# A change to a kernel

A Trainium2 kernel in raw Bass. Each change is traced through the code before it is run; then its result is given, and at the end why.

## The inputs

The reference program's inputs, by name, type and shape:

~~~text
L0_attn_x: float32 [8, 512, 128]
L0_attn_w_qkv: float32 [128, 3072]
L0_attn_w_out: float32 [1024, 128]
L0_attn_b_out: float32 [128]
L0_attn_ln_gamma: float32 [128]
L0_attn_ln_beta: float32 [128]
L0_ffn_gate_w: float32 [8, 128]
L0_ffn_w_up: float32 [8, 256, 128]
L0_ffn_w_down: float32 [8, 128, 256]
L0_ffn_expert_bias: float32 [8]
L1_attn_W_qkv: float32 [128, 3072]
L1_attn_b_qkv: float32 [3072]
L1_attn_W_out: float32 [1024, 128]
L1_attn_b_out: float32 [128]
L1_ffn_router_w: float32 [8, 128]
L1_ffn_wg: float32 [8, 128, 512]
L1_ffn_wu: float32 [8, 128, 512]
L1_ffn_wd: float32 [8, 512, 128]
~~~

## The kernel

This version passes the check below. Parts that the changes do not touch are left out, as marked.

~~~python
import numpy as np
import concourse.bass as bass
from concourse import mybir
from contextlib import ExitStack
P = 128
DIM = 128
BATCHES = 8
SEQ = 512
TILES_B = SEQ // P
TILES = BATCHES * TILES_B
INNER = 1024
GROUPS = INNER // P
N_GROUPS = BATCHES * GROUPS
EXPERTS = 8
TOP_K = 2
HID0 = 256
UP0 = EXPERTS * HID0
HID1 = 512
CAP = int(1.25 * BATCHES * SEQ / EXPERTS)
SLOTS = EXPERTS * CAP
SLOT_TILES = CAP // P
SLOT_ROWS = SLOTS // P
HALF_CAP = CAP // 2
LN_EPS = 1e-5
OUT_EPS = 1e-6
TOPW_EPS = 1e-6
TOP_BIT = 29
OUTSIDE = P
HEADS = (4, 2)
WIDTH = (32, 64)
WHEN = (
# ... lines 32 to 39 stand in the diff
C_BEFORE = C_IDENT + P
C_LOWER = C_BEFORE + P
C_SLOT0 = C_LOWER + EXPERTS * EXPERTS
C_SAME = C_SLOT0 + EXPERTS
C_COUNT = C_SAME + P
C_ROW = C_COUNT + P
C_EMPTY = C_ROW + 1
C_WIDTH = C_EMPTY + SLOT_ROWS
def constants():
    c = np.zeros((P, C_WIDTH), np.float32)
    c[:, C_IDENT:C_BEFORE] = np.eye(P)
    c[:, C_BEFORE:C_LOWER] = np.triu(np.ones((P, P)), 1)
    c[:, C_LOWER:C_SLOT0] = np.tril(np.ones((EXPERTS, EXPERTS)), -1).reshape(-1)
    c[:, C_SLOT0:C_SAME] = np.arange(EXPERTS) * CAP
    c[:, C_SAME:C_COUNT] = np.tile(np.eye(EXPERTS), (P // EXPERTS, P // EXPERTS))
    c[:, C_COUNT:C_ROW] = np.arange(P)
    c[:, C_ROW] = np.arange(P)
    c[:, C_EMPTY:] = np.arange(P)[:, None] + P * (np.arange(SLOT_ROWS) % SLOT_TILES)
    return c
def program_order():
    order, streams = [], []
    def stream(part, at, calls, steps, start, end):
        streams.append((part, at, calls, steps, start, end))
    def flush():
        events = []
        for i, (part, at, calls, steps, start, end) in enumerate(streams):
            t = start
            for _ in range(calls):
                events.append((t, i, part, at))
                t += (end - start) / steps
        events.sort(key=lambda e: e[:2])
        order.extend((part, *at) for _, _, part, at in events)
        streams.clear()
    def experts0(s, at, routed):
        stream("load0", (s,), 2, 2, at - 1, at + 0.9)
# ... lines 75 to 89 stand in the diff
            queue("last", (l, n), 2, 2, n)
            queue("project", (l, n), 3, 3, n)
            queue("maxima", (l, n), heads * TILES_B, heads * TILES_B, n)
            queue("rows", (l, n), 1, 1, n)
            queue("probs", (l, n), heads * TILES_B + 1, heads * TILES_B + 1, n)
            start, end = WHEN[l]["probs"]
            pair = start + (end - start) * 3 * heads / (heads * TILES_B + 1)
            stream("sums", (l, n), 1, 1, at + n + 1 + pair - 0.001, at + n + 1 + pair - 0.001)
            queue("mix", (l, n), 5, 5, n)
            if g == GROUPS - 1:
                queue("out", (l, b), 9, 12, n)
                if l == 0:
                    queue("finish", (b,), 1, 1, n)
                    queue("settle", (b,), 2, 2, n)
            if g == 0:
# ... lines 105 to 110 stand in the diff
    attention(0, at)
    experts0(1, at + N_GROUPS + OUT_OF_ATTENTION, True)
    flush()
    order.append(("experts1", 0))
    stream("fold", (), 1, 1, -GROUPS, -GROUPS)
    attention(1, 0)
    flush()
    order.append(("experts1", 1))
    return order
class Ring:
    def __init__(self, places):
        self.places = list(places)
        self.busy = set()
        self.at, self.nth, self.number, self.former, self.current = {}, {}, {}, {}, {}
    def take(self, key):
        place = next(p for p in self.places if p not in self.busy)
        self.places.remove(place)
        self.places.append(place)
        self.busy.add(place)
        self.at[key] = place
        self.number[key] = len(self.number)
        self.former[key] = self.current.get(place)
        self.nth[key] = self.nth[self.former[key]] + 1 if self.former[key] else 0
        self.current[place] = key
    def give(self, key):
        self.busy.remove(self.at[key])
class Engine:
    def __init__(self, queue):
        self.queue = queue
        self.seen = {}
    def wait_ge(self, semaphore, value):
        if self.seen.get(semaphore.name, 0) < value:
            self.queue.wait_ge(semaphore, value)
            self.seen[semaphore.name] = value
class Plan:
    def __init__(self, order):
        self.products = Ring((0, 1, 5, 2, 3))
        self.mixed, self.other = Ring((4,)), Ring((6, 7))
        self.moments, self.xn, self.xt = Ring(range(3)), Ring(range(2)), Ring(range(3))
        parts = dict(prepare0=self.prepare0, compute0=self.compute0, route=self.route,
                     project=self.project, maxima=self.maxima, rows=self.rows, probs=self.probabilities,
                     last=self.last, sums=self.sums, mix=self.mix, out=self.out, finish=self.finish, settle=self.settle, ahead=self.ahead, fold=self.fold, experts1=self.experts1)
        play(order, parts)
        rings = (self.products, self.mixed, self.other)
        self.bank = {k: p for r in rings for k, p in r.at.items()}
        self.nth = {k: n for r in rings for k, n in r.nth.items()}
        self.fills, count = {}, dict.fromkeys(range(8), 0)
        for r in rings:
            for k in r.at:
                if k[0] not in ("o", "settle"):
                    count[self.bank[k]] += 1
                    self.fills[k] = count[self.bank[k]]
    def once(self, ring, key):
        ring.take(key)
        ring.give(key)
    def normalise(self, key):
        self.moments.take(key)
        yield
        self.moments.give(key)
        self.xn.take(key)
        yield
        self.once(self.other, ("norm", key))
        self.xn.give(key)
        self.xt.take(key)
    def scored(self, key):
        yield from self.normalise(key)
        yield
        self.once(self.other, ("logit", key))
        self.xt.give(key)
        yield
        yield
        yield
    def prepare0(self, s, b):
        return self.scored(("f", s, b))
    def route(self, s, b):
        return self.scored(("r", s, b))
    def ahead(self, l, b):
        yield from self.normalise(("a", l, b))
        yield
    def compute0(self, s, b):
# ... lines 191 to 207 left out
    def maxima(self, l, n):
        for i in range(HEADS[l] * TILES_B):
            self.once(self.products, ("score", l, n, i))
# ... lines 211 to 229 left out
    def mix(self, l, n):
# ... lines 231 to 265 left out
    def experts1(self, s):
# ... lines 267 to 273 left out
        def turn(e):
            for part in range(2):
                self.once(self.other, ("rows", s, e, part))
# ... lines 277 to 287 left out
def play(order, parts):
    under_way = {}
    for part, *numbers in order:
        if part in parts:
            key = (part, *numbers)
            if key not in under_way:
                under_way[key] = parts[part](*numbers)
            next(under_way[key], None)
def build(nc, x, w_qkv0, w_out0, b_out0, gamma0, beta0, gate0, up0, down0, bias0,
# ... lines 297 to 309 left out
    with ExitStack() as ctx:
# ... lines 311 to 319 left out
        before = cst[:, C_BEFORE:C_LOWER]
# ... lines 321 to 344 left out
        gate_score = [sb(f"score{i}", [P, TILES_B, EXPERTS]) for i in range(2)]
        gate_value = [sb(f"value{i}", [P, TILES_B, EXPERTS]) for i in range(2)]
        gate_rank = [sb(f"rank{i}", [P, TILES_B, EXPERTS]) for i in range(2)]
# ... lines 348 to 361 left out
        r_score, r_value = (sb(n, [P, TILES_B, EXPERTS]) for n in ("r_score", "r_value"))
# ... lines 363 to 365 left out
        class Carve:
            def __init__(self, at=0):
                self.at = at
            def __call__(self, *shape):
# ... lines 370 to 376 left out
                return ap.rearrange(f"p ({names}) -> p {names}", **dict(zip("abcd", shape)))
# ... lines 378 to 404 left out
        W, R = carve(TILES, EXPERTS), carve(TILES, EXPERTS)
# ... lines 406 to 438 left out
        step_done = sem("step_done")
# ... lines 440 to 447 left out
        routed = sem("routed")
# ... lines 449 to 462 left out
        got_consts, got_small = sem("got_consts"), sem("got_small")
# ... lines 464 to 543 left out
        def _(queue):
            pe = Engine(queue)
# ... lines 546 to 557 left out
            def turn_rows_of(key):
                i = plan.xn.at[key]
                pe.wait_ge(normed, plan.xn.number[key] + 1)
                pe.wait_ge(got_consts, 16)
# ... lines 562 to 572 left out
            def prepare0(s, b):
# ... lines 574 to 579 left out
            def route(s, b):
# ... lines 581 to 586 left out
            def ahead(l, b):
# ... lines 588 to 642 left out
            def maxima(l, n):
# ... lines 644 to 646 left out
                for h in range(HEADS[l]):
                    for qt in range(TILES_B):
                        bk, done = place(("score", l, n, h * TILES_B + qt))
                        product(l, bk, st, 0, h, slice(qt * P, (qt + 1) * P), False).then_inc(done, 1)
                        yield
            def rows_of_maxima(l, n):
                n_top = HEADS[l] * TILES_B
                pe.wait_ge(*read(("score", l, n, n_top - 1)))
# ... lines 655 to 699 left out
            def mix(l, n):
# ... lines 701 to 765 left out
            def turn_gathered(s, e):
                i = e % 2
                pe.wait_ge(*experts_in(rows_ready, s, e, 16 * SLOT_TILES))
                for part, (lo, hi) in enumerate(((0, 4), (4, SLOT_TILES))):
                    bk, done = place(("rows", s, e, part))
                    turn(bk, [rows_in[i][:, t, 0:DIM] for t in range(lo, hi)]).then_inc(done, 1)
            def experts1(s):
# ... lines 773 to 775 left out
                for e in range(EXPERTS):
# ... lines 777 to 794 left out
                    for part, (lo, hi) in enumerate(((0, 4), (4, SLOT_TILES))):
                        bk, done = place(("narrow", s, e, part))
# ... lines 797 to 802 left out
            play(order, dict(prepare0=prepare0, route=route, ahead=ahead, compute0=compute0, project=project,
                             maxima=maxima, rows=rows_of_maxima, probs=probabilities, last=last_tiles, sums=sums_of, mix=mix,
                             out=project_out, fold=fold, experts1=experts1))
        @block.scalar
        def _(queue):
            act = Engine(queue)
# ... lines 809 to 848 left out
            def prepare0(s, b):
                g, key = b % 2, ("f", s, b)
                yield from normalise(key, b)
# ... lines 852 to 868 left out
            def route(s, b):
                yield from normalise(("r", s, b), b)
# ... lines 871 to 876 left out
            def ahead(l, b):
                yield from normalise(("a", l, b), b)
                fill_xt(("a", l, b))
                yield
            def compute0(s, b):
                def up(e):
                    n = (s * BATCHES + b) * EXPERTS + e
                    h = hid0[s][(b * EXPERTS + e) % 3]
                    for c in range(2):
                        key = ("up", s, b, e, c)
                        part = h[:, c, :]
                        if c == 0:
# ... lines 889 to 895 left out
                            S_.activation(part, psum[:, bank[key], :], ACT.Relu).then_inc(released[bank[key]], 1)
                        act.wait_ge(*read(key))
                        S_.activation(part, part, ACT.Square).then_inc(squared, 1)
# ... lines 899 to 968 left out
            def mix(l, n):
# ... lines 970 to 985 left out
            def experts1(s):
                def turn_gathered(e):
# ... lines 988 to 993 left out
                    for part, (lo, hi) in enumerate(((0, 4), (4, SLOT_TILES))):
                        key = ("rows", s, e, part)
                        act.wait_ge(*written(key))
                        S_.activation(flat[:, lo * P:hi * P], psum[:, bank[key], 0:(hi - lo) * P],
                                      ACT.Copy).then_inc(rows_high, 1)
                def split_weights(e):
                    i = e % 2
                    act.wait_ge(*experts_in(gate_up_in, s, e, 32))
                    if e >= 2:
                        act.wait_ge(*written(("wide", s, e - 2, HID1 // P - 1, 1)))
                    else:
                        act.wait_ge(*region_free(s))
                    for j, w in enumerate((wg, wu)):
                        S_.activation(stack[i][:, 0, 2 * j, :], w[:, i, :], ACT.Copy).then_inc(weights_high, 1)
                split_weights(0)
                turn_gathered(0)
                for e in range(EXPERTS):
                    i = e % 2
                    for f in range(HID1 // P):
                        for half in range(2):
                            at = (e * HID1 // P + f) * 2 + half
                            key = ("gate", s, e, f, half)
                            if at >= 3:
                                old = divmod(at - 3, 2 * HID1 // P)
                                act.wait_ge(*read(("wide", s, old[0], *divmod(old[1], 2))))
                            else:
                                act.wait_ge(*region_free(s))
                            act.wait_ge(*written(key))
                            S_.activation(gated[at % 3], psum[:, bank[key], 0:HALF_CAP], ACT.Silu).then_inc(
                                released[bank[key]], 1)
                            if f == 0 and half == 0 and e + 1 < EXPERTS:
                                split_weights(e + 1)
                    if e + 1 < EXPERTS:
                        turn_gathered(e + 1)
                    if e >= 2:
                        act.wait_ge(*all_scattered(s, e - 2))
                    act.wait_ge(slot_weights, s * EXPERTS + e + 1)
                    for part, (lo, hi) in enumerate(((0, 4), (4, SLOT_TILES))):
                        key = ("narrow", s, e, part)
                        act.wait_ge(*written(key))
                        for t in range(lo, hi):
                            ins = S_.activation(rows_out[i][:, t, :], psum[:, bank[key], (t - lo) * P:(t - lo + 1) * P],
                                                ACT.Identity, scale=slot_weight[:, e, t:t + 1])
                        ins.then_inc(released[bank[key]], 1)
                yield
            play(order, dict(load0=load0, prepare0=prepare0, route=route, ahead=ahead, compute0=compute0,
                             project=project, rows=rows_of_maxima, probs=probabilities, last=last_tiles, mix=mix,
                             settle=settle, experts1=experts1))
        @block.vector
        def _(queue):
            dve = Engine(queue)
            counts = {}
            def tick(ins, semaphore=step_done):
                ins.then_inc(semaphore, 1)
                counts[semaphore.name] = counts.get(semaphore.name, 0) + 1
                return semaphore, counts[semaphore.name]
            def give(ins, key):
                ins.then_inc(released[bank[key]], 1)
                return read(key)
            x_done = [(got_x[b], 16) for b in range(BATCHES)]
            latest = {}
            def moments(key, sources):
                i = plan.moments.at[key]
                if plan.moments.former[key]:
                    dve.wait_ge(*standardised(plan.moments.former[key]))
                st = [tick(V_.bn_stats(stats[i][:, t, :], sources[t])) for t in range(TILES_B)]
                for t in range(TILES_B):
                    dve.wait_ge(*st[t])
                    ins = V_.bn_aggr(mv[i][:, t, :], stats[i][:, t, :])
                    tick(ins, var_ready if t == TILES_B - 1 else step_done)
            def normalise(key, b):
                if key[:2] == ("a", 1):
                    x_done[b] = got_x[b], 32
                dve.wait_ge(*x_done[b])
                moments(key, [X[:, b * TILES_B + t, :] for t in range(TILES_B)])
                yield
                yield
            def ranks(value, rank):
                wide = [P, TILES_B, EXPERTS, EXPERTS]
                vj = value.unsqueeze(2).to_broadcast(wide)
# ... lines 1074 to 1090 stand in the diff
                    cols = slice(c, c + SEQ)
                    dve.wait_ge(up_high, s * UP0 // SEQ + j + 1)
                    tick(V_.tensor_tensor(up_halves[s][:, 1, cols], weights0[s][0][:, cols],
                                          up_halves[s][:, 0, cols].bitcast(fp32), ALU.subtract), up_low)
                yield
            weight_done = {}
            def prepare0(s, b):
                g, key = b % 2, ("f", s, b)
                yield from normalise(key, b)
                hx = stack[X_STACK[s]]
                dve.wait_ge(x_high, s * BATCHES + b + 1)
                tick(V_.tensor_tensor(hx[:, g, 1, :], xT[plan.xt.at[key]][:, :], hx[:, g, 0, :].bitcast(fp32),
                                      ALU.subtract), x_low)
                yield
                yield
                score, value, rank, weight = (t[g][:, :, :] for t in (gate_score, gate_value, gate_rank, gate_weight))
                bias = gate_b[:, :].unsqueeze(1).to_broadcast([P, TILES_B, EXPERTS])
                dve.wait_ge(*read(("logit", key)))
# ... lines 1109 to 1118 stand in the diff
                yield
            def compute0(s, b):
                weight = gate_weight[b % 2]
                def up(e):
                    at = b * EXPERTS + e
                    key = ("up", s, b, e, 1)
                    if at >= 3:
                        dve.wait_ge(*written(("down", s, *divmod(at - 3, EXPERTS))))
                    elif s:
                        for slot in (IDLE, IDLE + 1):
                            for event in idle_tile(slot):
                                dve.wait_ge(*event)
                    dve.wait_ge(*written(key))
                    give(V_.tensor_scalar(hid0[s][at % 3][:, 1, :], psum[:, bank[key], :], 0.0, None, ALU.max), key)
                def down(e):
                    key = ("down", s, b, e)
                    dve.wait_ge(*written(key))
                    dve.wait_ge(*weight_done[s, b])
                    dve.wait_ge(*x_done[b])
                    for t in range(TILES_B):
                        tile = b * TILES_B + t
                        ins = V_.scalar_tensor_tensor(
                            out=X[:, tile, :], in0=psum[:, bank[key], t * P:(t + 1) * P], scalar=weight[:, t, e:e + 1],
                            in1=X[:, tile, :], op0=ALU.mult, op1=ALU.add)
                        x_done[b] = give(ins, key) if t == TILES_B - 1 else tick(ins)
                up(0)
                yield
                for e in range(EXPERTS):
                    if e + 1 < EXPERTS:
                        up(e + 1)
                        yield
                    down(e)
                    yield
            def project(l, n):
                b, g = divmod(n, GROUPS)
                hv = halves[n % 2]
                for which, (w, hi, lo) in enumerate((("q", QH, QL), ("k", KH, KL))):
                    key = (w, l, n)
                    if n >= 2:
                        dve.wait_ge(*all_stacked(l, n - 2))
                    dve.wait_ge(high, (l * N_GROUPS + n) * 2 + which + 1)
                    if l:
                        bias = bqk[:, which * GROUPS + g:which * GROUPS + g + 1]
                        give(V_.scalar_tensor_tensor(out=hv[:, lo, :], in0=psum[:, bank[key], :], scalar=bias,
                                                     in1=hv[:, hi, :].bitcast(fp32), op0=ALU.add, op1=ALU.subtract), key)
                    else:
                        give(V_.tensor_tensor(hv[:, lo, :], psum[:, bank[key], :], hv[:, hi, :].bitcast(fp32),
                                              ALU.subtract), key)
                    yield
                if n < N_STACK:
                    at, plain, full, slot = PARTS[l][-1]
                    if stack_free(l, n):
                        dve.wait_ge(*stack_free(l, n))
                    if plain > at:
                        tick(V_.memset(stack[n][at:plain, 0, slot:slot + HEADS[l], :].bitcast(fp32), 0.0))
                    tick(V_.memset(stack[n][at:full, 1, slot:slot + HEADS[l], :].bitcast(fp32), 1.0), ones_set)
                yield
            def maxima(l, n):
                i = n % 2
                if n >= 2:
                    dve.wait_ge(*written(("top", l, n - 2)))
                elif l:
                    dve.wait_ge(*written(("top", 0, N_GROUPS - 2 + n)))
                for j in range(HEADS[l] * TILES_B):
                    key = ("score", l, n, j)
                    dve.wait_ge(*written(key))
                    give(V_.reduce_max(top[i][:, j:j + 1], psum[:, bank[key], :], AX.X), key)
                    yield
            def rows_of_maxima(l, n):
                i, n_top, key = n % 2, HEADS[l] * TILES_B, ("top", l, n)
                if n >= 2:
                    dve.wait_ge(*all_max_rows(l, n - 2))
                dve.wait_ge(max_high, l * N_GROUPS + n + 1)
                give(V_.scalar_tensor_tensor(
                    out=ml[i][0:n_top, :], in0=psum[0:n_top, bank[key], 0:P], scalar=-1.0,
                    in1=mh[i][0:n_top, :].bitcast(fp32), op0=ALU.mult, op1=ALU.subtract), key)
                yield
            def mix(l, n):
                b, g = divmod(n, GROUPS)
                i, key = n % 2, ("dn", l, n)
# ... lines 1199 to 1207 left out
                    yield
                    yield
                else:
                    dve.wait_ge(*written(key))
                    for q in range(TILES_B):
                        c = slice(q * P, (q + 1) * P)
                        done = tick(V_.reciprocal(psum[:, bank[key], c], psum[:, bank[key], c]))
                        yield
                if g == 0 and b:
                    dve.wait_ge(*written(("out", l, b - 1)))
                elif g == 0:
                    dve.wait_ge(*arena_free(l))
                dve.wait_ge(*read(("o", l, n)))
                if l == 0:
                    back = ("back", l, n)
                    dve.wait_ge(*written(back))
                    give(V_.tensor_tensor(mixed[l][:, g, :], weighted[l][i], psum[:, bank[back], :], ALU.mult), back)
                else:
                    dve.wait_ge(*done)
                    give(V_.tensor_tensor(mixed[l][:, g, :], weighted[l][i], psum[:, bank[key], :], ALU.mult), key)
                yield
            def row(r):
                return rows[:, r, :].unsqueeze(1).to_broadcast([P, TILES_B, DIM])
            def project_out(l, b):
                key, xb = ("out", l, b), X[:, b * TILES_B:(b + 1) * TILES_B, :]
                rows_b = psum[:, bank[key], :].rearrange("p (t d) -> p t d", t=TILES_B)
                for _ in range(8):
                    yield
                dve.wait_ge(got_small, 16 * N_SMALL)
                if l:
                    dve.wait_ge(*read(("fold",)))
                    dve.wait_ge(*written(key))
                    a = tick(V_.tensor_tensor(rows_b, rows_b, row(3), ALU.add))
                    dve.wait_ge(*a)
                    dve.wait_ge(*x_done[b])
                    x_done[b] = give(V_.tensor_tensor(xb, xb, rows_b, ALU.add), key)
                else:
                    if b:
                        dve.wait_ge(y_normed, b)
                    dve.wait_ge(*written(key))
                    latest["y"] = give(V_.tensor_tensor(y[:, :, :], rows_b, row(0), ALU.add), key)
                yield
            def finish(b):
                dve.wait_ge(*latest["y"])
                moments(("y", b), [y[:, t, :] for t in range(TILES_B)])
                yield
            def settle(b):
                key, xb = ("settle", b), X[:, b * TILES_B:(b + 1) * TILES_B, :]
                rows_b = psum[:, bank[key], :].rearrange("p (t d) -> p t d", t=TILES_B)
                yield
                dve.wait_ge(y_normed, b + 1)
                a = tick(V_.tensor_tensor(rows_b, rows_b, row(1), ALU.mult))
                dve.wait_ge(*a)
                a = tick(V_.tensor_tensor(rows_b, rows_b, row(2), ALU.add))
                dve.wait_ge(*a)
                dve.wait_ge(*x_done[b])
                x_done[b] = give(V_.tensor_tensor(xb, xb, rows_b, ALU.add), key)
                yield
            def fold():
                key = ("fold",)
                dve.wait_ge(got_small, 16 * N_SMALL)
                dve.wait_ge(*written(key))
                give(V_.tensor_tensor(rows[:, 3, :], psum[:, bank[key], 0:DIM], rows[:, 3, :], ALU.add), key)
                yield
            def route(s, b):
                key, here = ("r", s, b), slice(b * TILES_B, (b + 1) * TILES_B)
                wide = [P, TILES_B, EXPERTS]
                score, value = r_score[:, :, :], r_value[:, :, :]
                yield from normalise(key, b)
                yield
                bk = bank["logit", key]
                view = psum[:, bk, 0:TILES_B * EXPERTS].rearrange("p (t e) -> p t e", t=TILES_B)
                dve.wait_ge(*written(("logit", key)))
                if "route" in latest:
                    dve.wait_ge(*latest["route"])
                a = tick(V_.tensor_reduce(r_top[:, :], view, AX.X, ALU.max))
                dve.wait_ge(*a)
                give(V_.tensor_tensor(value, view, r_top[:, :].unsqueeze(2).to_broadcast(wide), ALU.subtract),
                     ("logit", key))
                yield
# ... lines 1288 to 1310 stand in the diff
                yield
            def bits(v):
                return v.bitcast(i32)
            def search(s):
                key = ("weights", s)
                dve.wait_ge(*region_free(s))
                dve.wait_ge(*written(key))
                c = give(V_.tensor_copy(weight_t, psum[:, bank[key], 0:TILES * EXPERTS]), key)
                dve.wait_ge(got_consts, 16)
                t0 = tick(V_.tensor_copy(same_bf16, same_expert))
                dve.wait_ge(*t0)
                t0 = tick(V_.memset(bits(thr), 0))
                a = tick(V_.memset(bits(cand), 1 << TOP_BIT))
                dve.wait_ge(*c)
                for bit in range(TOP_BIT, -1, -1):
                    key = ("reach", s, bit)
                    dve.wait_ge(*a)
                    a = tick(V_.tensor_scalar(reach, weight_t, cand, None, ALU.is_ge, ALU.add, accum_out=cnt), searching)
                    dve.wait_ge(*written(key))
                    a = give(V_.tensor_scalar(bits(bit_step), psum[:, bank[key], 0:1], float(CAP), float(1 << bit),
                                              ALU.is_ge, ALU.mult), key)
                    dve.wait_ge(*a)
                    if bit:
                        dve.wait_ge(*t0)
                        a = tick(V_.scalar_tensor_tensor(out=bits(cand), in0=bits(bit_step), scalar=1 << (bit - 1),
                                                         in1=bits(thr), op0=ALU.bitwise_or, op1=ALU.bitwise_or))
                    t0 = tick(V_.tensor_tensor(bits(thr), bits(thr), bits(bit_step), ALU.bitwise_or))
                dve.wait_ge(*t0)
                tick(V_.tensor_copy(thr_wide, thr.to_broadcast([P, P])), searching)
            def positions(s):
                wide = [P, TILES, EXPERTS]
                key = ("threshold", s)
                thr_b = psum[:, bank[key], 0:EXPERTS].unsqueeze(1).to_broadcast(wide)
                over, tied = flags[:, 0], flags[:, 1]
                dve.wait_ge(*written(key))
                tick(V_.tensor_tensor(over, W, thr_b, ALU.is_gt))
                a = give(V_.tensor_tensor(tied, W, thr_b, ALU.is_equal), key)
                dve.wait_ge(*a)
                tick(V_.scalar_tensor_tensor(out=tied, in0=W, scalar=0.0, in1=tied, op0=ALU.is_gt, op1=ALU.mult),
                     searching)
                flat = "p a t e -> p (a t e)"
                n_flags = 2 * TILES * EXPERTS
                key = ("totals", s)
                dve.wait_ge(*written(key))
                a = give(V_.tensor_copy(scan[0].rearrange(flat), psum[:, bank[key], 0:n_flags]), key)
                i, shift = 0, 1
                while shift < TILES:
                    src, dst = scan[i], scan[1 - i]
                    dve.wait_ge(*a)
                    a = tick(V_.tensor_tensor(dst[:, :, shift:, :], src[:, :, shift:, :], src[:, :, :TILES - shift, :],
                                              ALU.add))
                    dve.wait_ge(*a)
                    a = tick(V_.tensor_copy(dst[:, :, :shift, :], src[:, :, :shift, :]))
                    i, shift = 1 - i, shift * 2
                upto, pos = scan[i], scan[1 - i]
                key = ("inside", s)
                dve.wait_ge(*a)
                dve.wait_ge(*written(key))
                a = give(V_.tensor_copy(pos.rearrange(flat), psum[:, bank[key], 0:n_flags]), key)
                dve.wait_ge(*a)
                a = tick(V_.tensor_tensor(pos[:, :, 1:, :], pos[:, :, 1:, :], upto[:, :, :TILES - 1, :], ALU.add))
                all_over = upto[:, 0, TILES - 1:TILES, :].to_broadcast(wide)
                pos_o, pos_t = pos[:, 0], pos[:, 1]
                dve.wait_ge(*a)
                a = tick(V_.tensor_tensor(pos_t, pos_t, all_over, ALU.add))
                dve.wait_ge(*a)
                a = tick(V_.scalar_tensor_tensor(out=tied, in0=pos_t, scalar=float(CAP), in1=tied,
                                                 op0=ALU.is_lt, op1=ALU.mult))
                m0, m1, m2 = tmp
                dve.wait_ge(*a)
                a = tick(V_.tensor_tensor(m0, over, pos_o, ALU.mult))
                dve.wait_ge(*a)
                a = tick(V_.tensor_tensor(m1, tied, pos_t, ALU.mult))
                dve.wait_ge(*a)
                a = tick(V_.tensor_tensor(m0, m0, m1, ALU.add))
                dve.wait_ge(*a)
                a = tick(V_.tensor_tensor(m0, m0, slot0.to_broadcast(wide), ALU.add))
                dve.wait_ge(*a)
                a = tick(V_.tensor_tensor(kept, over, tied, ALU.add))
                for k in range(TOP_K):
                    dve.wait_ge(*a)
                    a = tick(V_.scalar_tensor_tensor(out=m1, in0=R, scalar=float(k), in1=kept,
# ... lines 1393 to 1420 left out
                for k in range(TOP_K):
                    part = slice(k * TILES, (k + 1) * TILES)
                    c = tick(V_.tensor_tensor(tile_part[:, part, :], hot_rows[:, part, :],
# ... lines 1424 to 1428 left out
                for j in range(0, n_all, step):
                    part = [P, step, P]
# ... lines 1431 to 1433 left out
                    tick(V_.tensor_tensor(within_hot[j // step % 2], count.unsqueeze(1).to_broadcast(part),
                                          within_flat[:, j:j + step].unsqueeze(2).to_broadcast(part), ALU.is_equal), hot)
# ... lines 1436 to 1446 left out
            def experts1(s):
                def turn_gathered(e):
# ... lines 1449 to 1453 left out
                    for part, (lo, hi) in enumerate(((0, 4), (4, SLOT_TILES))):
                        key = ("rows", s, e, part)
                        dve.wait_ge(rows_high, (s * EXPERTS + e) * 2 + part + 1)
# ... lines 1457 to 1488 left out
            play(order, dict(load0=load0, prepare0=prepare0, compute0=compute0, project=project, maxima=maxima,
                             rows=rows_of_maxima, mix=mix, out=project_out, finish=finish, settle=settle, route=route,
                             ahead=lambda l, b: normalise(("a", l, b), b), fold=fold, experts1=experts1))
        @block.gpsimd
        def _(queue):
            pool = Engine(queue)
# ... lines 1495 to 1505 left out
            def of_batch(kind):
                def part(s, b):
                    invert_deviation((kind, s, b))
                    yield
                return part
# ... lines 1511 to 1570 left out
            play(order, dict(prepare0=of_batch("f"), route=of_batch("r"), ahead=of_batch("a"), probs=probabilities,
                             finish=finish, experts1=experts1))
        @block.sync
        def _(queue):
            sp = Engine(queue)
# ... lines 1576 to 1588 left out
            def load_attention(l):
# ... lines 1590 to 1594 left out
                if l == 0:
                    sp.wait_ge(got_consts, 16)
# ... lines 1597 to 1616 left out
            def rows_of_maxima(l, n):
# ... lines 1618 to 1620 left out
                for r, part in enumerate((mh[i], ml[i])):
                    Y_.dma_start(st[at + r:at + r + 1, 0, slot:slot + HEADS[l], :].rearrange(
                        "a h (t q) -> a (h t) q", t=TILES_B).bitcast(fp32),
                        part[0:HEADS[l] * TILES_B, :].bitcast(fp32)).then_inc(max_rows[s], 16)
                yield
            def route(s, b):
# ... lines 1627 to 1633 left out
                here = slice(SLOT_TILES + b * TILES_B, SLOT_TILES + (b + 1) * TILES_B)
                Y_.dma_start(tokens_v[:, here, 0:DIM], xn[i][:, :, :]).then_inc(tokens_stored[i], 16)
                yield
            def keep(s, b):
                here, of_x = slice(SLOT_TILES + b * TILES_B, SLOT_TILES + (b + 1) * TILES_B), slice(b * TILES_B, (b + 1) * TILES_B)
                sp.wait_ge(*x_settled(s, b))
                Y_.dma_start(sums_v[:, here, :], X[:, of_x, :]).then_inc(sums_stored, 16)
                sp.wait_ge(routed, s * BATCHES + b + 1)
                Y_.dma_start(tokens_v[:, here, DIM:], W[:, of_x, :]).then_inc(weights_stored, 16)
# ... lines 1643 to 1676 left out
            load(cst[:, :], consts, got_consts)
# ... lines 1678 to 1687 left out
            play(order, dict(load0=load0, load_attention=load_attention, project=project, rows=rows_of_maxima,
                             route=route, keep=keep, experts1=experts1))
# ... lines 1690 to 1718 left out
def kernel(**inputs):
    import concourse.bacc as _bacc
    from concourse.bass_utils import run_bass_kernel_spmd as _run
# ... lines 1722 to 1730 left out
~~~

## The check

Each version is built for the chip and then run in the instruction-level simulator with its race detector on. The run must end, and the outputs must be finite and agree with the reference within bounds. A version can fail by a data race, a semaphore race, a deadlock, NaN or inf, wrong values, a read of memory that it has not written, or a refusal by the build. The simulator fills memory that was never written with NaN and refuses most reads of bytes that still belong to an earlier tile.

## Change 1, to the kernel above

~~~diff
--- before.py
+++ after.py
@@ -32,8 +32,10 @@
     dict(project=(-0.11, 0.70), maxima=(0.97, 1.84), rows=(1.94, 1.94), probs=(2.25, 3.17), last=(3.25, 3.37),
          mix=(3.94, 4.55), out=(4.53, 5.01), ahead=(-2.32, -0.75), finish=(4.91, 4.91), settle=(5.57, 5.86)),
     dict(project=(-0.11, 0.54), maxima=(1.02, 1.60), rows=(1.80, 1.80), probs=(2.32, 3.28), last=(3.18, 3.47),
-         mix=(3.94, 4.52), out=(4.63, 5.17), ahead=(-2.45, -0.80), route=(5.19, 7.18), keep=(8.11, 8.11)))
+         mix=(3.94, 4.52), out=(4.63, 5.17), ahead=(-2.45, -0.80), route=(5.19, 6.90), ranks=(6.90, 7.60), keep=(8.11, 8.11)))
 EXPERT_ROUNDS = 1.6
+PREPARE = 1.3
+RANK = 0.4
 INTO_ATTENTION = 1.2
 OUT_OF_ATTENTION = 2.7
 C_IDENT = 0
@@ -75,15 +77,18 @@
         for b in range(BATCHES):
             here = at + b * EXPERT_ROUNDS
             stream("compute0", (s, b), 16, 16, here, here + EXPERT_ROUNDS)
-            stream("prepare0", (s, b), 5, 5, here - EXPERT_ROUNDS, here - 0.05)
+            stream("prepare0", (s, b), 5, 5, here - PREPARE * EXPERT_ROUNDS, here - RANK * EXPERT_ROUNDS)
+            stream("prepare0", (s, b), 5, 5, here - RANK * EXPERT_ROUNDS, here - 0.02)
             if routed:
-                stream("route", (0, b), 6, 5, here + EXPERT_ROUNDS, here + 2 * EXPERT_ROUNDS)
-                stream("keep", (0, b), 1, 1, here + 2.4 * EXPERT_ROUNDS, here + 2.4 * EXPERT_ROUNDS)
+                stream("route", (0, b), 6, 6, here + EXPERT_ROUNDS, here + 1.85 * EXPERT_ROUNDS)
+                stream("route", (0, b), 11, 11, here + 1.85 * EXPERT_ROUNDS, here + 2.5 * EXPERT_ROUNDS)
+                stream("keep", (0, b), 1, 1, here + 2.7 * EXPERT_ROUNDS, here + 2.7 * EXPERT_ROUNDS)
     def attention(l, at):
         heads = HEADS[l]
         stream("load_attention", (l,), 1, 1, at - GROUPS, at - GROUPS)
         def queue(part, numbers, calls, steps, n):
             start, end = WHEN[l][part]
+            part = dict(ranks="route").get(part, part)
             stream(part, numbers, calls, steps, at + n + start, at + n + end)
         for n in range(N_GROUPS):
             b, g = divmod(n, GROUPS)
@@ -105,6 +110,7 @@
                 queue("ahead", (l, b), 3, 3, n)
             if g == GROUPS - 1 and l == 1:
                 queue("route", (1, b), 6, 6, n)
+                queue("ranks", (1, b), 11, 11, n)
                 queue("keep", (1, b), 1, 1, n)
     at = EXPERT_ROUNDS * BATCHES - INTO_ATTENTION
     experts0(0, 0, False)
@@ -1074,17 +1080,20 @@
                 ve = value.unsqueeze(3).to_broadcast(wide)
                 if "ranks" in latest:
                     dve.wait_ge(*latest["ranks"])
+                dve.wait_ge(got_consts, 16)
                 a = tick(V_.tensor_tensor(beats[:, :, :, :], vj, ve, ALU.is_gt))
                 c = tick(V_.tensor_tensor(equal[:, :, :, :], vj, ve, ALU.is_equal))
+                yield
                 dve.wait_ge(*c)
-                dve.wait_ge(got_consts, 16)
                 c = tick(V_.tensor_tensor(equal[:, :, :, :], equal[:, :, :, :], lower.to_broadcast(wide), ALU.mult))
+                yield
                 dve.wait_ge(*a)
                 dve.wait_ge(*c)
                 c = tick(V_.tensor_tensor(beats[:, :, :, :], beats[:, :, :, :], equal[:, :, :, :], ALU.add))
+                yield
                 dve.wait_ge(*c)
                 latest["ranks"] = tick(V_.tensor_reduce(rank, beats[:, :, :, :], AX.X, ALU.add))
-                return latest["ranks"]
+                yield
             def load0(s):
                 yield
                 for j, c in enumerate(range(0, UP0, SEQ)):
@@ -1109,10 +1118,11 @@
                 dve.wait_ge(got_small, 16 * N_SMALL)
                 v = tick(V_.tensor_tensor(value, score, bias, ALU.add))
                 dve.wait_ge(*v)
-                r = ranks(value, rank)
-                dve.wait_ge(*r)
+                yield from ranks(value, rank)
+                dve.wait_ge(*latest["ranks"])
                 v = tick(V_.scalar_tensor_tensor(out=value, in0=rank, scalar=float(TOP_K), in1=score,
                                                  op0=ALU.is_lt, op1=ALU.mult))
+                yield
                 dve.wait_ge(*v)
                 weight_done[s, b] = tick(V_.scalar_tensor_tensor(out=weight, in0=value, scalar=0.5, in1=value,
                                                                  op0=ALU.mult, op1=ALU.mult))
@@ -1288,23 +1298,30 @@
                 yield
                 dve.wait_ge(logits_exp, s * BATCHES + b + 1)
                 a = tick(V_.tensor_reduce(r_sum[:, :], score, AX.X, ALU.add))
+                yield
                 dve.wait_ge(*a)
                 a = tick(V_.reciprocal(r_inv[:, :], r_sum[:, :]))
+                yield
                 dve.wait_ge(*a)
                 a = tick(V_.tensor_tensor(score, score, r_inv[:, :].unsqueeze(2).to_broadcast(wide), ALU.mult))
+                yield
                 dve.wait_ge(*a)
                 if s == 0:
                     dve.wait_ge(*read(("out", 0, BATCHES - 1)))
-                a = ranks(score, R[:, here, :])
-                dve.wait_ge(*a)
+                yield from ranks(score, R[:, here, :])
+                dve.wait_ge(*latest["ranks"])
                 a = tick(V_.scalar_tensor_tensor(out=value, in0=R[:, here, :], scalar=float(TOP_K), in1=score,
                                                  op0=ALU.is_lt, op1=ALU.mult))
+                yield
                 dve.wait_ge(*a)
                 a = tick(V_.tensor_reduce(r_sel[:, :], value, AX.X, ALU.add))
+                yield
                 dve.wait_ge(*a)
                 a = tick(V_.tensor_scalar(r_sel[:, :], r_sel[:, :], TOPW_EPS, None, ALU.add))
+                yield
                 dve.wait_ge(*a)
                 a = tick(V_.reciprocal(r_inv[:, :], r_sel[:, :]))
+                yield
                 dve.wait_ge(*a)
                 latest["route"] = tick(V_.tensor_tensor(W[:, here, :], value, r_inv[:, :].unsqueeze(2).to_broadcast(wide),
                                                         ALU.mult), routed)
~~~

### Trace

1. Hunks in order.
- Timing table: layer 1 `route` ends at 6.90, and a `ranks` window (6.90, 7.60) is added, plus `PREPARE = 1.3` and `RANK = 0.4`.
- `experts0`: `prepare0` becomes 5+5 calls, `route` becomes 6+11 calls, and `keep` moves to 2.7 rounds.
- `queue` maps `ranks` to part `route`, and layer 1 queues 11 more `route` calls.
- `ranks` becomes a generator with four yields. It touches `beats`, `equal` and `latest["ranks"]`, and the `got_consts` wait moves up.
- `prepare0` on Vector uses `yield from ranks` and gains one more yield.
- `route` on Vector gains yields between steps. It touches `r_value`, `r_score`, `r_sum`, `r_inv`, `r_sel`, `R`, `W`, `step_done` and `routed`.

2. Do the call counts match the yields? In `prepare0`, calls 1 and 2 are `normalise`, call 3 is `x_low`, and call 4 is empty. Call 5 is the bias add plus the two compares, calls 6 to 8 are the rest of `ranks`, call 9 is the `is_lt` product, and call 10 is `weight_done`. That gives ten calls for 5+5.
In `route`, calls 1 to 3 cover `normalise` and a yield, call 4 writes `r_top` and `value`, and call 5 is empty. Call 6 is the sum, call 7 the reciprocal, call 8 the scaling of `score`, and calls 9 to 12 are `ranks`. Call 13 writes `value`, 14 reduces it, 15 adds the epsilon, 16 takes the reciprocal, and 17 writes `W`. That gives 17 for 6+11, so no body is left unfinished.

3. `weight_done[s, b]` must exist before `down(0)`. Call 10 of `prepare0` sits at here - 0.032 - 0.1216 = here - 0.1536, and `compute0` starts at here. The dictionary entry is there when it is read.

4. `beats` and `equal` are single buffers, now held across yields. Can a `prepare0` ranking interleave with a `route` ranking?
One period is 1.6. For `prepare0`, call 5 is at here - 2.08 + 4*0.288 = -0.928; calls 6, 7 and 8 are at -0.64, -0.5184 and -0.3968. Modulo 1.6 these are 0.672, 0.96, 1.082 and 1.203.
For `route`, the second stream starts at 2.96 with step 1.04/11 = 0.09455. Call 9 is at 3.149, and calls 10 to 12 are at 3.244, 3.338 and 3.433. Modulo 1.6 these run from 1.549 through 0.044 and 0.138 to 0.233.
The intervals 0.672..1.203 and 1.549..1.833 are disjoint. Each new ranking also waits on `latest["ranks"]`, set by the finished previous one, so the scratch is not mixed.

5. Inside `ranks`, `dve.wait_ge(*c)` guards the `equal` product. The third part waits on both `a` and `c`, and the reduction waits on `c`. These tuples are generator locals, so interleaving cannot replace them. The moved `got_consts` wait still precedes the read of `lower`.

6. `r_value` is also one buffer, held from call 4 to call 17. Does route(0, b+1) reach call 4 before route(0, b) has finished call 17?
With offsets from here(b):
- Call 17 of b is the second stream's index 10: 2.96 + 10*0.09455 = 3.9055.
- Call 16 of b is at 3.8109.
- The first stream runs 1.6 to 2.96 in six steps of 0.22667. Call 4 is index 3, at 1.6 + 0.68 = 2.28. For b+1 this is 1.6 + 2.28 = 3.88.
So 3.8109 < 3.88 < 3.9055. The sort gives call 16(b), call 4(b+1), call 17(b).

7. First trip, b = 0. Call 13 of batch 0 writes `value` with the selected scores. Calls 14 to 16 produce `r_sel` and `r_inv`. Then call 4 of batch 1 issues `V_.tensor_tensor(value, view, r_top..., ALU.subtract)`, where `value` is the same `r_value[:, :, :]`. Then call 17 of batch 0 issues `V_.tensor_tensor(W[:, here, :], value, r_inv..., ALU.mult)`. It reads the bytes just overwritten.

8. Does the guard in call 4 close this? It is `if "route" in latest: dve.wait_ge(*latest["route"])`, and `latest["route"]` is assigned only in call 17. At call 4 of batch 1 it is absent; at call 4 of batch 2 it names batch 0, not batch 1. A wait cannot cover an instruction placed later in the same queue, so the guard does not help.

9. Is the subtract at least ordered before the read? The subtract increments `released[bank[...]]` through `give`. Call 17 waits only on `a`, the `step_done` tick of call 16, which is older. Call 4 already waited for its own later `r_top` tick on the same semaphore, so `Engine.seen` drops call 17's wait altogether.
Between the two lies one `compute0(1, b+1+1)`-type event. Correcting that label: the offset 3.9 is here(b+2) + 0.7, so the batch is b+2, call 8, which is `up(4)`. It waits on `down` and `up` products, not on this `read(("logit", ...))`. A chain through PSUM ring reuse would need the left-out `compute0` plan lines; no printed line supplies one.

10. The Trainium skill's Vector page states that the pipeline drain does not make a same-engine read-after-write safe and that AWS's compiler treats one as needing a semaphore. The kernel itself follows that rule with a wait before nearly every dependent read. Here the write of `r_value` by batch b+1 and its read by batch b have no such wait: a race in bookkeeping terms, and the wrong batch's data besides.

11. Middle and last trips: with b = 3, batch 4's call 4 falls at the same relative offset, giving the same order. For b = 7 there is no batch 8, so its `W` slice is intact. Batches 0 to 6 get `(logit - max)` of the next batch times their own inverse, values at or below zero instead of normalised weights.

12. Remaining scratch: `r_inv` is rewritten by call 7 of b+1 at 4.56, after 3.9055. `r_score` is last read in call 13 at 3.5273; Scalar's exp of b+1 waits for the subtract at 3.88. Layer 1 routes are eight rounds apart, so windows 5.19..7.60 do not overlap. `keep` at 4.32 follows call 17, and its `routed` wait covers `W`. No deadlock shows in these lines.

13. Ranking: the `r_value` overlap is fixed by the issue order on every schedule. The detector should meet the unordered subtract and multiply on `r_value` before outputs are compared. Should a hidden chain order them, wrong routing weights remain as the failure. The forecast is a data race, with wrong values second.

Verdict before the run: it fails with a data race (chance of passing: 4 in 100).

### Result

The version failed with a data race.

~~~text
RaceCondition: Single-core race (core 0)
READ(r_value) without proper synchronization with prior op WRITE(r_value) which is DVE instruction #2166, but this READ is only synchronized with DVE instructions through #2165.
Prior Instruction I-28937 : DVE TensorTensor wait:S[step_done]>=580 out=[dt.float32@r_value_set:[[32, 128], [1, 32]]] in=[dt.float32@psum_set+3584:[[4096, 128], [1, 32]], dt.float32@soft0_set:[[4, 128], [1, 4], [0, 8]]] op=AluOpType.subtract  update:S[released7]++1
Current Instruction I-28940 : DVE TensorTensor out=[dt.float32@arena_set+19968:[[20480, 128], [1, 32]]] in=[dt.float32@r_value_set:[[32, 128], [1, 32]], dt.float32@soft3_set:[[4, 128], [1, 4], [0, 8]]] op=AluOpType.mult  update:S[routed]++1
~~~

## Trying a fix

Steps 6 to 9 found it. WRITE(r_value) #2166, I-28937, is the next batch's call 4 subtract; READ(r_value), I-28940, is the older batch's call 17 multiply, synchronized only through #2165. A repair can issue call 17 first, so `latest["route"]` guards the reuse.

~~~diff
--- before.py
+++ after.py
@@ -82,5 +82,5 @@
             if routed:
                 stream("route", (0, b), 6, 6, here + EXPERT_ROUNDS, here + 1.85 * EXPERT_ROUNDS)
-                stream("route", (0, b), 11, 11, here + 1.85 * EXPERT_ROUNDS, here + 2.5 * EXPERT_ROUNDS)
+                stream("route", (0, b), 11, 11, here + 1.85 * EXPERT_ROUNDS, here + 2.4 * EXPERT_ROUNDS)
                 stream("keep", (0, b), 1, 1, here + 2.7 * EXPERT_ROUNDS, here + 2.7 * EXPERT_ROUNDS)
     def attention(l, at):
~~~

Step 0.08 puts call 17 at 3.76, before the next call 4 at 3.88, which then waits on `latest["route"]`. Ranking calls 9 to 12 run from 3.12 to 3.36, modulo 1.6 from 1.52 through 0.16, clear of `prepare0` at 0.672 to about 1.21. Call counts and `keep` at 4.32 stay. Layer 1 is untouched. The remaining risk is a second fault in later code that the first one hid. Chance of passing: 88 in 100.

The patched version passed the check.

The run confirms the new order, call 17 before the next call 4; the patched version was not run on a chip. The patch cures the fault: the multiply now reads its own batch's `value`, and the existing guard names that batch. It gives up a little of the spread, the last 11 calls ending at 2.4 rounds instead of 2.5, and keeps every split. Another place to mend is `r_value` itself, doubled by batch parity as `gate_value` is; that was not run, and Scalar's exp, whose lines are left out, would have to use the same copy.

## Why change 1 failed

The next batch's call 4 is issued before call 17 and overwrites the single `r_value` that call 17 still has to read. The message reports this as a same-engine read after a write with no semaphore between them; a wait there alone would only order the read of the wrong values. Before the change, call 6 held the whole tail of `route` at 3.2, and the next batch's call 4 came at 4.16, so its guard always named the batch before. A chip would be harmed too, since even in strict order the multiply reads the next batch's values (not run).

The trace in hindsight. Step 6 decided it, and steps 7 to 9 hold. Step 3 is false in "here - 0.032 - 0.1216": the end is `here - 0.02`, so the step is 0.62/5 = 0.124 and call 10 is at here - 0.144. Step 4 repeats this in "-0.5184 and -0.3968"; the values are -0.516 and -0.392, or 1.084 and 1.208 modulo 1.6. The ranking intervals stay disjoint. Step 9 left a possible hidden chain through the plan's unprinted lines; the result settles that none ordered this pair. Step 12's claim that Scalar's exp waits for the subtract rested on left-out lines. The wrong weights of step 11 were not seen in a run, which stopped at the race; the patched version removes their cause too.

To carry over. When a generator that holds a single scratch buffer is split into more scheduled calls, compute the time of its last use against the next batch's first write. A guard recorded only at that last use cannot protect that use if the next batch's write is issued first.
